# A change to a kernel

A Trainium2 kernel in raw Bass. Each change is traced through the code before it is run; then its result is given, and at the end why.

## The inputs

The reference program's inputs, by name, type and shape:

~~~text
x: float32 [16, 256, 256]
ctx_768: float32 [16, 256, 192]
L0_xattn_ln1_g: float32 [256]
L0_xattn_ln1_b: float32 [256]
L0_xattn_ln2_g: float32 [256]
L0_xattn_ln2_b: float32 [256]
L0_xattn_ln3_g: float32 [256]
L0_xattn_ln3_b: float32 [256]
L0_xattn_sa_wq: float32 [256, 1024]
L0_xattn_sa_wk: float32 [256, 1024]
L0_xattn_sa_wv: float32 [256, 1024]
L0_xattn_sa_wo: float32 [1024, 256]
L0_xattn_sa_bo: float32 [256]
L0_xattn_ca_wq: float32 [256, 1024]
L0_xattn_ca_wk: float32 [192, 1024]
L0_xattn_ca_wv: float32 [192, 1024]
L0_xattn_ca_wo: float32 [1024, 256]
L0_xattn_ca_bo: float32 [256]
L0_xattn_ff_w1: float32 [256, 2048]
L0_xattn_ff_b1: float32 [2048]
L0_xattn_ff_w2: float32 [1024, 256]
L0_xattn_ff_b2: float32 [256]
~~~

## The kernel

This version passes the check below. Parts that the changes do not touch are left out, as marked.

~~~python
from contextlib import ExitStack
import concourse.bass as bass
from concourse import mybir
F32 = mybir.dt.float32
F32R = mybir.dt.float32r
ACT = mybir.ActivationFunctionType
ALU = mybir.AluOpType
AX = mybir.AxisListType
P = 128
B, S, D = 16, 256, 256
DC = 192
H, DH = 16, 64
DA = H * DH
FF = 4 * D
KD = D // P
TT = S // P
PAIRS = H // 2
SLOTS = B * PAIRS
ATT = 2 * SLOTS
XW = TT * D
SCALE = float(DH) ** -0.5
EPS = 1e-5
CH = 1024
HC = CH // 2
NCH = 6
HALF = PAIRS // 2
HOLD = 8
QTR = 4
QUARTERS = (2, 5, 6, 7)
OWN = (slice(0, 64), slice(64, 128))
OTHER = (slice(64, 128), slice(0, 64))
K1, Q1, K2 = range(3)
COPIES = 4
AHEAD = 3
def sequence(n):
    return n if n < B else (n - HOLD) % B
class Slot:
    def __init__(self, c, count, per=1):
        self.c, self.count, self.per = c, count, per
    def has(self, k):
        return 0 <= k < self.count
    def wait(self, eng, sem, k, unit=1, short=0):
        if k > 0:
            eng.wait_ge(sem, k * unit - short)
    def x_cols(self, n, first=0, cols=XW):
        seq = sequence(n) if self.per == 1 else 2 * n
        start = seq % HOLD * XW + first
        return slice(start, start + cols)
def run_slots(first, last, count, body, per=1):
    for c in range(first, last):
        body(Slot(c, count, per))
def block_kernel(nc, x, ctxt, ln1_g, ln1_b, ln2_g, ln2_b, ln3_g, ln3_b, sa_wq, sa_wk, sa_wv, sa_wo,
                 sa_bo, ca_wq, ca_wk, ca_wv, ca_wo, ca_bo, ff_w1, ff_b1, ff_w2, ff_b2, out):
    ctx = ExitStack()
    with ctx:
        def sb(name, shape, dt=F32):
            return ctx.enter_context(nc.sbuf_tensor(name, shape, dt))
        def pb(name, shape):
            return ctx.enter_context(nc.psum_tensor(name, shape, F32))
        def sem(name):
            return ctx.enter_context(nc.semaphore(name))
        WA = sb("WA", [P, NCH, 2, CH], F32R)
        WB = sb("WB", [P, NCH, 2, CH], F32R)
        WO = sb("WO", [P, PAIRS, 2, D], F32R)
        XR = sb("XR", [P, HOLD * XW])
        QKS = sb("QKS", [P, 2, 4, S], F32R)
        HT = sb("HT", [P, 2, 2, KD, S], F32R)
        CT = sb("CT", [P, 2, 3, S], F32R)
        VR = sb("VR", [P, 2, TT, 2, 256], F32R)
        PT = sb("PT", [P, 2, 2 * TT * S])
        PH = sb("PH", [P, 2, 2 * TT * S], F32R)
        PL = sb("PL", [P, 2 * TT * S], F32R)
        RX = sb("RX", [P, 2, 2, 3, S], F32R)
        XN = sb("XN", [P, XW])
        HF = sb("HF", [P, XW])
        RB = sb("RB", [P, 2, S])
        VF = sb("VF", [P, S])
        ON = sb("ON", [P, 2, S])
        OT = sb("OT", [P, 2, TT * P], F32R)
        STG = sb("STG", [P, CH])
        IDN = sb("IDN", [P, P])
        BOUT = sb("BOUT", [P, D])
        LNG = sb("LNG", [P, 3, 2, KD])
        B1 = sb("B1", [P, 2 * FF // P])
        ST6 = sb("ST6", [P, 4, 6])
        MV = sb("MV", [P, 4, 2])
        VE = sb("VE", [P, 4])
        RSTD = sb("RSTD", [P, 4])
        MHALF = sb("MHALF", [P, 4])
        NM = sb("NM", [P, 4])
        DEN = sb("DEN", [P, 2, 4])
        RDEN = sb("RDEN", [P, 32])
        RDT = sb("RDT", [P, 2, 32])
        QKB = pb("QKB", [P, 512])
        VB = pb("VB", [P, 512])
        S1 = pb("S1", [P, 2, 512])
        PTB = pb("PTB", [P, 2, 512])
        PVB = pb("PVB", [P, 512])
        WOP = pb("WOP", [P, 512])
        DS = nc.dram_tensor("denominators", (4, 32, P), F32, kind="Internal").ap()
        def near(n):
            return (XN if n % 2 else HF)[:, :]
        def far(n):
            return (HF if n % 2 else XN)[:, :]
        HS = nc.dram_tensor("rows", (3, P, XW), F32, kind="Internal").ap()
        def raw(n, half):
            if half:
                return XR[:, (2 + n) * XW:(3 + n) * XW]
            if n < 4:
                return PT[:, n // 2, n % 2 * HC:(n % 2 + 1) * HC]
            return STG[:, 0:HC] if n == 4 else RB[:, :, :].rearrange("p a s -> p (a s)")
# ... lines 112 to 118 left out
        d_cx = sem("d_cx")
        d_hs = sem("d_hs")
        d_hl = sem("d_hl")
        d_fs = sem("d_fs")
        d_fl = sem("d_fl")
        d_dup = [sem(f"d_dup{n}") for n in range(2)]
        d_ds = [sem(f"d_ds{n}") for n in range(4)]
        d_rb = [sem(f"d_rb{n}") for n in range(2)]
# ... lines 127 to 130 left out
        s_pw = sem("s_pw")
# ... lines 132 to 150 left out
                self.act_hf = sem("act_hf")
# ... lines 152 to 160 left out
                self.dve_xn = sem("dve_xn")
                self.dve_th = sem("dve_th")
# ... lines 163 to 178 left out
            def __init__(self, n, W):
                self.n, self.W, self.cross = n, W, n == 1
            def h_passes(self, w, par):
                for k in range(KD):
                    for wp, ap in ((0, 0), (0, 1), (1, 0)):
                        yield self.W[:, w + k, wp, :], HT[:, par, ap, k, :]
            def kv_passes(self, w, par):
                if not self.cross:
                    yield from self.h_passes(w, par)
                    return
                for chunk, wp, tile in ((w, 0, 0), (w, 0, 2), (w, 1, 0), (w + 1, 0, 1), (w + 1, 1, 1)):
                    yield self.W[:, chunk, wp, :], CT[:, par, tile, :]
        attentions = (Attention(0, WA), Attention(1, WB))
        def pe_first_rows(e, k, bank):
            e.wait_ge(a.dve_xn, 1)
            for t in range(TT):
                last = e.transpose(bank[:, S + t * P:S + (t + 1) * P],
                                   XN[:, t * D + k * P:t * D + (k + 1) * P], IDN[:, :])
            last.then_inc(a.pe_h, 1)
        def pe_scores(e, sl):
            c = sl.c
            if sl.has(c):
                e.wait_ge(d_dup[c % 2], 16 * COPIES * (c // 2 + 1))
                sl.wait(e, a.act_exp, 2 * c)
                for i in range(2):
                    for qt in range(TT):
                        q = RX[:, c % 2, i, Q1, qt * P:(qt + 1) * P]
                        o = S1[:, i, qt * S:(qt + 1) * S]
                        e.matmul(o, q, RX[:, c % 2, i, K1, :], start=True, stop=False)
                        last = e.matmul(o, q, RX[:, c % 2, i, K2, :], start=False, stop=True)
                    last.then_inc(a.pe_s, 1)
        def pe_slot(e, sl):
# ... lines 211 to 268 left out
            if sl.has(c - 2):
# ... lines 270 to 283 left out
                last.then_inc(a.pe_pv, 1)
        def v_part(v, part):
            vr = VR[:, v // 2 % 2, v % 2, :, :]
            if part == 0:
                return vr.rearrange("p g (h d) -> p g h d", d=DH)[:, :, 0:4:3, :]
            return vr[:, :, DH:DH + P].rearrange("p g (h d) -> p g h d", d=DH)
        def act_first_rows(e, k, bank):
            e.wait_ge(a.pe_h, k + 1)
            e.activation(HF[:, k * S:(k + 1) * S], bank[:, S:2 * S], ACT.Identity,
                         bias=LNG[:, 0, 1, k:k + 1], scale=LNG[:, 0, 0, k:k + 1]).then_inc(a.act_hf, 1)
        def act_gain_bias(e, n, k):
            e.wait_ge(a.dve_th, n)
            h = near(n)[:, k * S:(k + 1) * S]
            e.activation(h, h, ACT.Identity, bias=LNG[:, n // B, 1, k:k + 1],
                         scale=LNG[:, n // B, 0, k:k + 1]).then_inc(a.act_hf, 1)
        def load_turned(e, dst, src, done, *parts):
            for q in parts:
                e.dma_start(dst[q * 32:(q + 1) * 32, :].rearrange("j (b f) -> j b f", b=4),
                            src[:, q * P:(q + 1) * P].rearrange("(b j) f -> j b f", b=4)).then_inc(done, 16)
        def act_load_rows(e, n, *parts):
            e.wait_ge(d_hs, 16 * n)
            e.wait_ge(a.pl_ht, 2 * n)
            if n >= B:
                e.wait_ge(a.pl_ct, 2 * (n - B + 1))
            load_turned(e, far(n), HS[0, :, :], d_hl, *parts)
        def act_load_ctx(e, n, *pieces):
            e.wait_ge(a.dve_th, n - 1)
            src = ctxt[sequence(n), :, :]
            for piece in pieces:
                k, part = divmod(piece, 4)
                col = k * P + (part - k * 2 * (part // 2)) * 32
                e.dma_start(near(n)[part * 32:(part + 1) * 32, k * S:(k + 1) * S].rearrange("j (g i) -> j g i", i=32),
                            src[:, col:col + 32].rearrange("(g j) i -> j g i", j=32)).then_inc(d_cx, 16)
        def act_slot(e, sl):
# ... lines 318 to 330 left out
                if pair in (3, 4):
                    act_gain_bias(e, seq + 1, pair - 3)
            if pair in (3, 4, 5) and sl.has(PAIRS * (seq + 2)) and seq + 2 >= B:
                act_load_ctx(e, seq + 2, *range(3 * (pair - 3), min(3 * (pair - 2), 8)))
            if sl.has(c):
                sl.wait(e, a.pe_t, c - 1)
                sl.wait(e, a.dve_rc, c - 1)
# ... lines 338 to 348 left out
                    e.wait_ge(d_dup[k % 2], 16 * COPIES * (k // 2))
                e.activation(QKS[:, k % 2, 0:2, :], QKB[:, :].rearrange("p (u s) -> p u s", u=2), ACT.Copy) \
                    .then_inc(a.act_hi, 1)
            if ATT - 3 <= c < ATT - 1:
                act_ffn_h(e, 0, c - ATT + 3)
            if sl.has(c - 1):
                s = c - 1
                sl.wait(e, a.pe_t, s + 1)
                sl.wait(e, a.pe_pv, s - 1)
                e.activation(PH[:, s % 2, :], PTB[:, :, :].rearrange("p i n -> p (i n)"), ACT.Copy) \
                    .then_inc(a.act_ph, 1)
            if prepares and pair == 1:
                act_load_rows(e, seq + 1, 2, 3)
        def dve_stats(e, sl, a, n, *tiles):
            for t in tiles or range(TT * sl.per):
                last = e.bn_stats(ST6[:, t, :], XR[:, sl.x_cols(n, t * D, D)])
                if t == TT * sl.per - 1:
                    last.then_inc(a.dve_st, 1)
        def dve_aggregate(e, sl, a, n):
            sl.wait(e, a.dve_st, n + 1)
            for t in range(TT * sl.per):
                last = e.bn_aggr(MV[:, t, :], ST6[:, t, :])
            last.then_inc(a.dve_mv, 1)
        def dve_normalize(e, sl, a, n, dest=None, tiles=()):
            sl.wait(e, a.pl_rs, n + 1)
            for t in tiles or range(TT * sl.per):
                rows = XR[:, sl.x_cols(n, t * D, D)]
                if dest is None:
                    to = XN[:, t * D:(t + 1) * D]
                else:
                    to = dest[t // TT].rearrange("p (a k t i) -> p t k a i", a=4, k=KD, t=TT)[:, t % TT]
                    rows = rows.rearrange("p (k a i) -> p k a i", a=4, k=KD)
                last = e.tensor_scalar(to, rows, MV[:, t, 0:1], RSTD[:, t:t + 1], ALU.subtract, ALU.mult)
                if t == TT * sl.per - 1:
                    last.then_inc(a.dve_xn, 1)
        def dve_turn_rows(e, n):
            e.wait_ge(d_hl, 64 * n)
            e.transpose(near(n).rearrange("p (g b j) -> p g b j", g=2 * TT, b=4),
                        far(n).rearrange("p (b g i) -> p g b i", b=4, g=2 * TT)).then_inc(a.dve_th, 1)
        def dve_turn_ctx(e, n):
            e.wait_ge(d_cx, 128 * (n - B + 1))
            e.wait_ge(a.pl_ht, 2 * n)
            e.transpose(far(n), near(n)).then_inc(a.dve_tc, 1)
        def dve_await_x(e, sl, n):
            if n < B:
                e.wait_ge(d_x[n % HOLD], 16 * (n // HOLD + 1))
            elif n < B + HOLD:
                sl.wait(e, a.dve_xo, sequence(n) + 1)
            else:
                e.wait_ge(d_x[n % HOLD], 16 * 3)
        def dve_p_low(e, s, i):
            cols = slice(i * TT * S, (i + 1) * TT * S)
            e.tensor_tensor(PL[:, cols], PTB[:, i, :], PH[:, s % 2, cols].bitcast(F32),
                            ALU.subtract).then_inc(a.dve_pl, 1)
        def dve_slot(e, sl):
            c = sl.c
# ... lines 405 to 433 left out
            if sl.has(c + AHEAD):
                k = c + AHEAD
                sl.wait(e, a.act_hi, k + 1)
                e.tensor_tensor(QKS[:, k % 2, 2:4, :], QKB[:, :].rearrange("p (u s) -> p u s", u=2),
                                QKS[:, k % 2, 0:2, :].bitcast(F32), ALU.subtract).then_inc(a.dve_lo, 1)
            if prepares and pair == 2:
                dve_turn_rows(e, seq + 1)
# ... lines 441 to 461 left out
        def pool_rstd(e, sl, a, n):
            tiles = TT * sl.per
            sl.wait(e, a.dve_mv, n + 1)
            e.tensor_scalar(VE[:, 0:tiles], MV[:, 0:tiles, 1], EPS, None, ALU.add).then_inc(a.pl_ve, 1)
            sl.wait(e, a.pl_ve, n + 1)
            e.tensor_tensor(RSTD[:, 0:tiles], VE[:, 0:tiles], MHALF[:, 0:tiles], ALU.pow).then_inc(a.pl_rs, 1)
        def pool_add_bias(e, sl, a, n, *tiles):
            sl.wait(e, a.dve_xn, n + 1)
            for t in tiles or range(TT * sl.per):
                xt = XR[:, sl.x_cols(n, t * D, D)]
                last = e.tensor_tensor(xt, xt, BOUT[:, :], ALU.add)
                if t == TT * sl.per - 1:
                    last.then_inc(a.pl_xb, 1)
        def pool_split_h(e, sl, n, k):
            sl.wait(e, a.act_hf, 2 * n + k + 1)
            if n > 1:
                sl.wait(e, a.pe_v, PAIRS * (n - 1))
                sl.wait(e, a.pe_qk, PAIRS * (n - 1))
            h = near(n)[:, k * S:(k + 1) * S]
            e.tensor_copy(HT[:, n % 2, 0, k, :], h).then_inc(a.pl_hh, 1)
            sl.wait(e, a.pl_hh, 2 * n + k + 1)
            e.tensor_tensor(HT[:, n % 2, 1, k, :], h, HT[:, n % 2, 0, k, :].bitcast(F32),
                            ALU.subtract).then_inc(a.pl_ht, 1)
        def pool_split_ctx(e, sl, n, k):
            m, par = n - B, n % 2
# ... lines 487 to 495 left out
            else:
                low = CT[64:128, par, 1, :]
                e.tensor_tensor(low, f[64:128], low.bitcast(F32), ALU.subtract).then_inc(a.pl_ct, 1)
                e.wait_ge(a.pl_ct, 2 * m + 2)
        def pool_split_wo(e, n, load, p):
            e.wait_ge(d_wst, 32 * load)
            k = PAIRS * n + p
            if n:
                e.wait_ge(a.pe_wo, SLOTS - PAIRS + p + 1)
            raw = STG[:, p % HALF * D:(p % HALF + 1) * D]
            e.tensor_copy(WO[:, p, 0, :], raw).then_inc(s_oh, 1)
            e.wait_ge(s_oh, k + 1)
            e.tensor_tensor(WO[:, p, 1, :], raw, WO[:, p, 0, :].bitcast(F32), ALU.subtract).then_inc(s_ow, 1)
        def pool_split_w(e, W, n, load, quarter, done):
            cols = slice(quarter * CH // QTR, (quarter + 1) * CH // QTR)
            k = QTR * (done + n) + quarter
            e.wait_ge(d_wst, 32 * load)
            if done == 0 and n < KD:
                e.tensor_scalar(STG[:, cols], STG[:, cols], SCALE, None, ALU.mult).then_inc(s_sc, 1)
                e.wait_ge(s_sc, k + 1)
            e.tensor_copy(W[:, n, 0, cols], STG[:, cols]).then_inc(s_ph, 1)
            e.wait_ge(s_ph, k + 1)
            e.tensor_tensor(W[:, n, 1, cols], STG[:, cols], W[:, n, 0, cols].bitcast(F32),
                            ALU.subtract).then_inc(s_pw, 1)
        def pool_weights(e, c):
            seq, pair = divmod(c, PAIRS)
# ... lines 522 to 540 left out
        def pool_slot(e, sl):
            c = sl.c
            seq, pair = divmod(c, PAIRS)
            prepares = c >= 0 and sl.has(PAIRS * (seq + 1))
            if sl.has(c):
                sl.wait(e, a.dve_vf, c + 1)
                sl.wait(e, a.pe_pv, c - c % 2 - 2)
                v = VF[:, :].rearrange("p (g h d) -> p g h d", g=2, d=DH)
                e.tensor_copy(v_part(c, 0), v).then_inc(a.pl_vh, 1)
                sl.wait(e, a.pl_vh, c + 1)
                e.tensor_tensor(v_part(c, 1), v, v_part(c, 0).bitcast(F32), ALU.subtract).then_inc(a.pl_v, 1)
            if pair == 7 and sl.has(PAIRS * (seq + 2)) and seq + 2 >= B:
                pool_split_ctx(e, sl, seq + 2, 0)
            if prepares:
                if pair == 0 and seq + 1 >= B:
                    pool_split_ctx(e, sl, seq + 1, 1)
                if pair in (3, 4):
                    pool_split_h(e, sl, seq + 1, pair - 3)
            pool_weights(e, c)
            if prepares and pair in (5, 6):
                if seq + 1 == B and pair == 5:
                    e.wait_ge(d_bo, 32)
                pool_add_bias(e, sl, a, seq + 1, pair - 5)
            if sl.has(c - 3):
                s = c - 3
                sl.wait(e, a.dve_ad, s + 1)
                e.wait_ge(d_rb[s % 2], 32 * (s // 2 + 1))
                e.tensor_tensor(ON[:, s % 2, :], ON[:, s % 2, :], RB[:, s % 2, :], ALU.mult).then_inc(a.pl_or, 1)
                sl.wait(e, a.pl_or, s + 1)
                sl.wait(e, a.pe_wo, s)
                e.tensor_copy(OT[:, 0, :], ON[:, s % 2, :]).then_inc(a.pl_oh, 1)
                sl.wait(e, a.pl_oh, s + 1)
                e.tensor_tensor(OT[:, 1, :], ON[:, s % 2, :], OT[:, 0, :].bitcast(F32),
                                ALU.subtract).then_inc(a.pl_o, 1)
            if pair == 5 and sl.has(PAIRS * (seq + 2)):
                pool_rstd(e, sl, a, seq + 2)
        NCK = B // 2
        FU = NCK * PAIRS
        CW = 2 * S
        class FfnStages:
            def __init__(self):
# ... lines 582 to 589 left out
                self.dve_mv = sem("dve_mv_f")
                self.dve_xn = sem("dve_xn_f")
                self.dve_th = sem("dve_th_f")
                self.dve_ch = sem("dve_ch_f")
                self.dve_ht = sem("dve_ht_f")
                self.dve_xo = sem("dve_xo_f")
                self.pl_ve = sem("pl_ve_f")
                self.pl_rs = sem("pl_rs_f")
                self.pl_xb = sem("pl_xb_f")
        fs = FfnStages()
        RXF = RX[:, :, :, :, :].rearrange("p r i u s -> p (r i u s)")
        FHT = ((RXF[:, 0:KD * CW], RXF[:, KD * CW:2 * KD * CW]), (PH[:, 0, :], PH[:, 1, :]))
        def rounded(chunk, part, k):
            return FHT[chunk % 2][part][:, k * CW:(k + 1) * CW]
        FH = HT[:, :, :, :, :].rearrange("p r a k s -> p (r a k s)") \
            .rearrange("p (r a s) -> p r a s", r=2, a=2)
        FG = PT[:, 0, :].rearrange("p (r s) -> p r s", r=2)
        FV = PT[:, 1, :].rearrange("p (r s) -> p r s", r=2)
        AG = (S1, PTB)
        OB = (QKB, VB)
        ROWS = (XN[:, :], HF[:, :])
        TURNED = (STG[:, 0:CW], STG[:, CW:2 * CW])
        def w1(k, part, col):
            return WA[:, 2 * k + col // CH, part, col % CH:col % CH + P]
        def w2(f, part):
            return WA[:, 4 + f // 4, part, (f % 4) * D:(f % 4 + 1) * D]
        def pe_ffn(e, sl):
            c = sl.c
            chunk, f = c // PAIRS, c % PAIRS
            if sl.has(c):
                if f == 0:
                    sl.wait(e, fs.dve_ht, KD * (chunk + 1))
                sl.wait(e, fs.dve_hf, c - 1)
                if c == 0:
                    e.wait_ge(s_pw, 2 * QTR * NCH)
                    e.wait_ge(a.act_exp, 2 * ATT)
                if c == 1:
                    e.wait_ge(a.dve_pl, 2 * ATT)
                for g in range(2):
                    n = 0
                    for k in range(KD):
                        for wp, ap in ((0, 0), (0, 1), (1, 0)):
                            last = e.matmul(AG[c % 2][:, g, :], w1(k, wp, g * FF + f * P),
                                            rounded(chunk, ap, k), start=n == 0, stop=n == 5)
                            n += 1
                last.then_inc(fs.pe_f1, 1)
            if sl.has(c - 1):
                s = c - 1
                f = s % PAIRS
                sl.wait(e, fs.dve_hl, s + 1)
                for t in range(2 * TT):
                    if f == 0 and t % 2 == 0:
                        sl.wait(e, fs.dve_xo, s, 1, PAIRS // 2 if t == 0 else 0)
                    for n, (hp, wp) in enumerate(((0, 0), (0, 1), (1, 0))):
                        last = e.matmul(OB[t // 2][:, (t % 2) * D:(t % 2 + 1) * D],
                                        FH[:, s % 2, hp, t * P:(t + 1) * P], w2(f, wp),
                                        start=f == 0 and n == 0 and t % 2 == 0,
                                        stop=f == PAIRS - 1 and n == 2, skip_group_check=True)
                last.then_inc(fs.pe_f2, 1)
        def act_ffn_h(e, chunk, k):
            e.wait_ge(fs.dve_th, 2 * (chunk + 1))
            e.activation(ROWS[k], ROWS[k], ACT.Identity, bias=LNG[:, 2, 1, k:k + 1],
                         scale=LNG[:, 2, 0, k:k + 1]).then_inc(fs.act_hf, 1)
        def act_ffn(e, sl):
            c = sl.c
            if sl.has(c):
                f = c % PAIRS
                sl.wait(e, fs.pe_f1, c + 1)
                sl.wait(e, fs.dve_hf, c - 1)
                if c == 0:
                    e.wait_ge(a.pe_t, ATT)
                e.activation(FG[:, c % 2, :], AG[c % 2][:, 1, :], ACT.Gelu,
                             bias=B1[:, PAIRS + f:PAIRS + f + 1]).then_inc(fs.act_g, 1)
            if c >= 0 and c % PAIRS == 5 and sl.has(c + PAIRS):
                for k in range(KD):
                    act_ffn_h(e, c // PAIRS + 1, k)
        def dve_ffn_turn(e, chunk, h):
            e.wait_ge(d_fl, 128 * (chunk + 1))
            for k in range(KD):
                last = e.transpose(ROWS[k][:, h * S:(h + 1) * S].rearrange("p (t b j) -> p t b j", t=TT, b=4),
                                   TURNED[h].rearrange("p (b k t i) -> p k t b i", b=4, k=KD, t=TT)[:, k])
            last.then_inc(fs.dve_th, 1)
        def dve_ffn_split(e, sl, chunk):
            for k in range(KD):
                sl.wait(e, fs.act_hf, KD * chunk + k + 1)
                if k == 0:
                    sl.wait(e, fs.pe_f1, PAIRS * (chunk - 1))
                e.tensor_copy(rounded(chunk, 0, k), ROWS[k]).then_inc(fs.dve_ch, 1)
                sl.wait(e, fs.dve_ch, KD * chunk + k + 1)
                e.tensor_tensor(rounded(chunk, 1, k), ROWS[k], rounded(chunk, 0, k).bitcast(F32),
                                ALU.subtract).then_inc(fs.dve_ht, 1)
        def dve_ffn(e, sl):
            c = sl.c
            chunk, f = c // PAIRS, c % PAIRS
            if c == 0:
                e.wait_ge(a.pe_t, ATT)
                e.wait_ge(a.pe_v, ATT)
                e.wait_ge(a.pe_qk, ATT)
            if sl.has(c):
                r = c % 2
                sl.wait(e, fs.act_g, c + 1)
                e.scalar_tensor_tensor(FV[:, r, :], AG[r][:, 0, :], B1[:, f:f + 1], FG[:, r, :],
                                       ALU.add, ALU.mult).then_inc(fs.dve_hf, 1)
                sl.wait(e, fs.dve_hf, c + 1)
                sl.wait(e, fs.pe_f2, c - 1)
                e.tensor_copy(FH[:, r, 0, :], FV[:, r, :]).then_inc(fs.dve_hh, 1)
                sl.wait(e, fs.dve_hh, c + 1)
                e.tensor_tensor(FH[:, r, 1, :], FV[:, r, :], FH[:, r, 0, :].bitcast(F32),
                                ALU.subtract).then_inc(fs.dve_hl, 1)
            if f == 0 and c > 0:
                sl.wait(e, fs.pe_f2, c)
                sl.wait(e, fs.pl_xb, chunk)
                for h in range(2):
                    cols = sl.x_cols(chunk - 1, h * XW)
                    e.tensor_tensor(XR[:, cols], OB[h][:, :], XR[:, cols], ALU.add) \
                        .then_inc(fs.dve_xo, PAIRS // 2)
            if sl.has(PAIRS * (chunk + 1)):
                if f == 1:
                    if chunk + 1 >= NCK // 2:
                        for r in (2 * chunk + 2, 2 * chunk + 3):
                            e.wait_ge(d_x[r % HOLD], 16 * 4)
                    dve_stats(e, sl, fs, chunk + 1)
                    dve_aggregate(e, sl, fs, chunk + 1)
                if f == 2:
                    dve_normalize(e, sl, fs, chunk + 1, ROWS)
                if f in (4, 5):
                    dve_ffn_turn(e, chunk + 1, f - 4)
                if f == 6:
                    dve_ffn_split(e, sl, chunk + 1)
        def pe_attention_slot(e, sl):
            pe_scores(e, sl)
            pe_slot(e, sl)
        def act_weights(e, n, half):
            e.wait_ge(d_wA[NCH * half + n], 16)
            e.activation(WA[:, n, 0, half * HC:(half + 1) * HC], raw(n, half), ACT.Copy,
                         scale=SCALE if n < KD else 1.0).then_inc(s_whi, 1)
        def dve_weights(e, n, half):
            cols = slice(half * HC, (half + 1) * HC)
            hi = WA[:, n, 0, cols].bitcast(F32)
            e.wait_ge(s_whi, NCH * half + n + 1)
            if n < KD:
                e.scalar_tensor_tensor(WA[:, n, 1, cols], raw(n, half), SCALE, hi, ALU.mult, ALU.subtract) \
                    .then_inc(s_wlo, 1)
            else:
                e.tensor_tensor(WA[:, n, 1, cols], raw(n, half), hi, ALU.subtract).then_inc(s_wlo, 1)
        def act_attention_slot(e, sl):
            act_slot(e, sl)
            if -2 <= sl.c <= 0:
                act_weights(e, 2 * sl.c + 4, 1)
                act_weights(e, 2 * sl.c + 5, 1)
            if sl.c == PAIRS * 2:
                e.wait_ge(d_sm, 16 * 5)
        def dve_attention_slot(e, sl):
            c = sl.c
            dve_slot(e, sl)
            if -2 <= c <= 0:
                dve_weights(e, 2 * c + 4, 1)
                dve_weights(e, 2 * c + 5, 1)
            if c == ATT - 11:
                e.wait_ge(a.dve_xo, B + HOLD + 2)
                dve_stats(e, zero_ffn, fs, 0, 0, 1)
            if c == ATT - 10:
                dve_stats(e, zero_ffn, fs, 0, 2, 3)
            if c == ATT - 9:
                dve_aggregate(e, zero_ffn, fs, 0)
            if c == ATT - 8:
                e.wait_ge(a.pl_ht, 4 * B)
                e.wait_ge(a.pl_ct, 2 * B)
                dve_normalize(e, zero_ffn, fs, 0, ROWS, (0, 1))
            if c == ATT - 7:
                dve_normalize(e, zero_ffn, fs, 0, ROWS, (2, 3))
            if ATT - 5 <= c < ATT - 3:
                dve_ffn_turn(e, 0, c - ATT + 5)
            if c == ATT - 1:
                dve_ffn_split(e, zero_ffn, 0)
        def pool_attention_slot(e, sl):
            pool_slot(e, sl)
            if sl.c == ATT - 9:
                pool_rstd(e, zero_ffn, fs, 0)
        def ffn(eng, slot, first=0):
            run_slots(first, FU + 1, FU, lambda sl: slot(eng, sl), per=2)
# ... lines 771 to 773 left out
        def _(e):
            xv = x.rearrange("b (t p) d -> p b t d", p=P)
            ov = out.rearrange("b (t p) d -> p b t d", p=P)
            XV = XR[:, :].rearrange("p (b t d) -> p b t d", b=HOLD, t=TT)
            def load_gains(n, *gain_and_bias):
                for m, v in enumerate(gain_and_bias):
                    e.dma_start(LNG[:, n, m, :], v.rearrange("(k p) -> p k", p=P),
                                allow_slow_non_contiguous=True).then_inc(d_g1 if n == 0 else d_sm, 16)
            def load_x(src, b):
                e.dma_start(XV[:, b % HOLD, :, :], src[:, b, :, :]).then_inc(d_x[b % HOLD], 16)
            def save_x(b):
                e.dma_start(ov[:, b, :, :], XV[:, b % HOLD, :, :]).then_inc(d_sv[b % HOLD], 16)
            def load_weights(n, half):
                w, k = (sa_wq, sa_wk, sa_wv)[n // KD], n % KD
                e.dma_start(raw(n, half), w[k * P:(k + 1) * P, half * HC:(half + 1) * HC]) \
                    .then_inc(d_wA[NCH * half + n], 16)
            load_x(xv, 0)
            for n in range(NCH):
# ... lines 792 to 795 left out
            def stage(src, dst=STG[:, :]):
                h = P // 2
                for part, rows in ((slice(0, h), src[0]), (slice(h, P), src[1])):
                    e.dma_start(dst[part], rows).then_inc(d_wst, 16)
            def stage_rows(w):
                v = w.rearrange("(g p) n -> p g n", p=P)
                stage((v[0:P // 2], v[P // 2:P]), STG[:, :].rearrange("p (g n) -> p g n", n=D))
            def store_rows(n):
                e.wait_ge(a.dve_xn, n + 1)
                if n > 1:
                    e.wait_ge(d_hl, 64 * (n - 1))
                e.dma_start(HS[0, :, :], near(n)).then_inc(d_hs, 16)
            def store_ffn_rows(chunk):
                e.wait_ge(fs.dve_xn, chunk + 1)
                if chunk:
                    e.wait_ge(d_fl, 128 * chunk)
                for h in range(2):
                    e.dma_start(HS[1 + h, :, :], ROWS[h]).then_inc(d_fs, 16)
            def load_ffn_rows(chunk):
                e.wait_ge(d_fs, 32 * (chunk + 1))
                if chunk:
                    e.wait_ge(fs.dve_th, 2 * chunk)
                else:
                    e.wait_ge(s_pw, 2 * QTR * NCH)
                for h in range(2):
                    load_turned(e, TURNED[h], HS[1 + h, :, :], d_fl, 0, 1, 2, 3)
            half = DA // 2
            def copy_ring(k):
                r, done = k % 2, d_dup[k % 2]
                e.wait_ge(a.dve_lo, k + 1)
                if k >= 2:
                    e.wait_ge(a.pe_s, 2 * (k - 1))
                for i in range(2):
                    e.dma_start(RX[OWN[i], r, i, :, :].bitcast(F32), QKS[OWN[i], r, 0:3, :].bitcast(F32)) \
                        .then_inc(done, 16)
                    e.dma_start(RX[OTHER[i], r, i, K1:Q1 + 1, :].bitcast(F32), QKS[OWN[i], r, 0:4:3, :].bitcast(F32)) \
                        .then_inc(done, 16)
            def save_den(s):
                e.wait_ge(a.dve_rt, s + 1)
                if s >= 4:
                    e.wait_ge(d_rb[s % 2], 32 * ((s - 4) // 2 + 1))
                e.dma_start(DS[s % 4, :, :].rearrange("j (b r) -> b j r", b=4),
                            RDT[:, s % 2, :]).then_inc(d_ds[s % 4], 16)
            def spread_den(s):
                e.wait_ge(d_ds[s % 4], 16 * (s // 4 + 1))
                if s >= 2:
                    e.wait_ge(a.pl_or, s - 1)
                for i in range(2):
                    e.dma_start(RB[OWN[i], s % 2, :],
                                DS[s % 4, TT * i:TT * (i + 1), :].rearrange("t p -> (t p)").partition_broadcast(P // 2)) \
                        .then_inc(d_rb[s % 2], 16)
            def stage_cross(n):
                w, k = (ca_wq, ca_wk, ca_wv)[n // 2], n % 2
                if n % 2 == 0:
                    stage((w[0:P // 2, :], w[P // 2:P, :]))
                elif n == 1:
                    stage((w[P:P + P // 2, :], w[P + P // 2:2 * P, :]))
                else:
                    stage((w[P:DC, :], w[P:DC, :]))
            def stage_ffn(n):
                if n < 4:
                    w = ff_w1[n // 2 * P:(n // 2 + 1) * P, n % 2 * CH:(n % 2 + 1) * CH]
                    stage((w[0:P // 2, :], w[P // 2:P, :]))
                else:
                    stage_rows(ff_w2[(n - 4) * half:(n - 3) * half, :])
            def spill(c):
                seq, pair = divmod(c, PAIRS)
                n = seq - 1
                if n < 0 or n % B >= HOLD:
                    return
                b = sequence(n)
                if pair == 5:
                    e.wait_ge(a.dve_xo, n + 1)
                    save_x(b)
                if pair == 7:
                    e.wait_ge(d_sv[b % HOLD], 16 * (n // B + 1))
                    load_x(xv if n < B else ov, (b + HOLD) % B)
            def weights(c):
# ... lines 874 to 877 left out
                if c == 0:
                    e.wait_ge(s_wlo, NCH)
                    stage_rows(sa_wo[0:half, :])
                if c == 1:
                    e.dma_start(BOUT[:, :], sa_bo.partition_broadcast(P)).then_inc(d_bo, 16)
                if 2 <= c < HOLD:
                    e.wait_ge(s_wlo, 2 * NCH)
                    load_x(xv, c)
                if c == 3:
# ... lines 887 to 892 left out
                if c == PAIRS + 4:
                    e.dma_start(B1[:, :], ff_b1.rearrange("(k p) -> p k", p=P),
                                allow_slow_non_contiguous=True).then_inc(d_sm, 16)
                if pair == 1 and 1 <= seq <= NCH:
                    if seq == 1:
                        e.wait_ge(s_ow, PAIRS)
                    else:
                        e.wait_ge(s_pw, QTR * (seq - 1))
                    stage_cross(seq - 1)
                if c == PAIRS * (NCH + 1) + 1:
                    e.wait_ge(s_pw, QTR * NCH)
                    stage_rows(ca_wo[0:half, :])
                if c == SLOTS - PAIRS - 1:
                    e.wait_ge(a.pl_xb, B)
                    e.dma_start(BOUT[:, :], ca_bo.partition_broadcast(P)).then_inc(d_bo, 16)
                if c == SLOTS + 1:
                    e.wait_ge(s_ow, PAIRS + HALF)
                    stage_rows(ca_wo[half:, :])
                if pair == 1 and B + 1 <= seq <= B + NCH:
                    if seq == B + 1:
                        e.wait_ge(s_ow, 2 * PAIRS)
                    else:
                        e.wait_ge(s_pw, QTR * (NCH + seq - B - 1))
                    stage_ffn(seq - B - 1)
                if pair == 0 and 0 <= seq < 2 * B - 1:
                    store_rows(seq + 1)
                if c == ATT - 6:
                    store_ffn_rows(0)
                if c == ATT - 5:
                    load_ffn_rows(0)
                if c == ATT - PAIRS:
                    e.wait_ge(a.pl_xb, 2 * B)
                    e.dma_start(BOUT[:, :], ff_b2.partition_broadcast(P)).then_inc(d_bo, 16)
            for c in range(-AHEAD, ATT + 2):
                if c >= 2:
                    spread_den(c - 2)
                if 1 <= c <= ATT:
                    save_den(c - 1)
                if 0 <= c - 1 + AHEAD < ATT and c - 1 >= -AHEAD:
                    copy_ring(c - 1 + AHEAD)
                weights(c)
                spill(c)
            for chunk in range(NCK):
                if chunk + 1 < NCK:
                    store_ffn_rows(chunk + 1)
                    load_ffn_rows(chunk + 1)
                e.wait_ge(fs.dve_xo, PAIRS * (chunk + 1))
                for b in (2 * chunk, 2 * chunk + 1):
                    save_x(b)
# ... lines 942 to 948 left out
        def _(e):
            e.memset(IDN[:, :], 0.0).then_inc(s_id0, 1)
            e.memset(MHALF[:, :], -0.5).then_inc(s_ini, 1)
            e.wait_ge(s_id0, 1)
            e.affine_select(out=IDN[:, :], in_=IDN[:, :], compare_op=ALU.not_equal, fill=1.0, base=0,
                            pattern=[[-1, P]], channel_multiplier=1).then_inc(s_id, 1)
            e.wait_ge(s_ini, 1)
            pool_rstd(e, zero, a, 0)
            pool_split_h(e, zero, 0, 0)
            pool_split_h(e, zero, 0, 1)
            pool_rstd(e, zero, a, 1)
            run_slots(0, ATT + 3, ATT, lambda sl: pool_attention_slot(e, sl))
            e.wait_ge(d_bo, 48)
            pool_add_bias(e, zero_ffn, fs, 0)
            for chunk in range(1, NCK):
                pool_rstd(e, zero_ffn, fs, chunk)
                pool_add_bias(e, zero_ffn, fs, chunk)
        @block.scalar
        def _(e):
            for n in range(KD):
                act_weights(e, n, 0)
            e.wait_ge(d_g1, 16 * 2)
            act_first_rows(e, 0, VB)
            act_first_rows(e, 1, PVB)
            for n in range(KD, NCH):
                act_weights(e, n, 0)
            run_slots(-AHEAD, ATT + 1, ATT, lambda sl: act_attention_slot(e, sl))
            for j in range(2):
                act_slot(e, Slot(ATT + 1 + j, ATT))
                act_ffn(e, Slot(j, FU, 2))
            ffn(e, act_ffn, 2)
        @block.vector
        def _(e):
            for r in range(2):
                for i in range(2):
                    e.memset(RX[OTHER[i], r, i, K2, :].bitcast(F32), 0.0).then_inc(s_ring, 1)
            e.memset(RDEN[:, :], 1.0).then_inc(s_ring, 1)
            dve_await_x(e, zero, 0)
            dve_stats(e, zero, a, 0)
            dve_aggregate(e, zero, a, 0)
            dve_normalize(e, zero, a, 0)
            for n in range(NCH):
                dve_weights(e, n, 0)
            run_slots(-AHEAD, ATT + 1, ATT, lambda sl: dve_attention_slot(e, sl))
            for j in range(3):
                dve_slot(e, Slot(ATT + 1 + j, ATT))
                dve_ffn(e, Slot(j, FU, 2))
            e.wait_ge(a.dve_xo, 2 * B)
            ffn(e, dve_ffn, 3)
        @block.tensor
        def _(e):
            e.wait_ge(s_id, 1)
            pe_first_rows(e, 0, VB)
            pe_first_rows(e, 1, PVB)
            e.wait_ge(s_ring, 4)
            run_slots(-AHEAD, ATT, ATT, lambda sl: pe_attention_slot(e, sl))
            for j in range(4):
                pe_slot(e, Slot(ATT + j, ATT))
                pe_ffn(e, Slot(j, FU, 2))
            ffn(e, pe_ffn, 4)
_INS = ['x', 'ctx_768', 'L0_xattn_ln1_g', 'L0_xattn_ln1_b', 'L0_xattn_ln2_g', 'L0_xattn_ln2_b',
# ... lines 1010 to 1013 left out
def kernel(**inputs):
# ... lines 1015 to 1020 left out
    for name in _INS:
        a = _np.ascontiguousarray(inputs[name])
        arrays[f"in_{name}_dram"] = a
        args.append(nc.dram_tensor(f"in_{name}_dram", a.shape, _mybir.dt.from_np(a.dtype),
                                   kind="ExternalInput").ap())
    args.append(nc.dram_tensor("out_dram", (B, S, D), F32, kind="ExternalOutput").ap())
# ... lines 1027 to 1030 left out
~~~

## The check

Each version is built for the chip and then run in the instruction-level simulator with its race detector on. The run must end, and the outputs must be finite and agree with the reference within bounds. A version can fail by a data race, a semaphore race, a deadlock, NaN or inf, wrong values, a read of memory that it has not written, or a refusal by the build. The simulator fills memory that was never written with NaN and refuses most reads of bytes that still belong to an earlier tile. The race detector takes semaphore waits and drains, with what follows from them, as order. Queue order serves between TensorE's matmuls and transposes, except in the row-tile case below; on another engine it does not order a compute instruction's write after an earlier compute instruction's read, whatever the distance. It also counts as data races, when nothing orders them, two engines on one PSUM bank and 32-partition quadrant, reads included; two matmuls from different row tiles of one tiling mode into one bank and quadrant; and two Pool instructions in which different Q7 cores both read or both write the same 16 partitions, the cores being counted from each operand's start partition. A wait on an engine's compute instruction covers its earlier compute instructions. Most reads of SBUF or PSUM bytes last written under another tensor's name are refused, padding included.

## Change 1, to the kernel above

~~~diff
--- before.py
+++ after.py
@@ -331,7 +331,7 @@
                 if pair in (3, 4):
                     act_gain_bias(e, seq + 1, pair - 3)
             if pair in (3, 4, 5) and sl.has(PAIRS * (seq + 2)) and seq + 2 >= B:
-                act_load_ctx(e, seq + 2, *range(3 * (pair - 3), min(3 * (pair - 2), 8)))
+                act_load_ctx(e, seq + 2, *((0,), (3,), (6, 7))[pair - 3])
             if sl.has(c):
                 sl.wait(e, a.pe_t, c - 1)
                 sl.wait(e, a.dve_rc, c - 1)
@@ -349,8 +349,11 @@
                     e.wait_ge(d_dup[k % 2], 16 * COPIES * (k // 2))
                 e.activation(QKS[:, k % 2, 0:2, :], QKB[:, :].rearrange("p (u s) -> p u s", u=2), ACT.Copy) \
                     .then_inc(a.act_hi, 1)
-            if ATT - 3 <= c < ATT - 1:
-                act_ffn_h(e, 0, c - ATT + 3)
+            if ATT - 8 <= c < ATT - 4:
+                load_ffn_rows(e, 0, 2 * (c - ATT + 8) + 1)
+            if c == ATT - 2:
+                act_ffn_h(e, 0, 0)
+                act_ffn_h(e, 0, 1)
             if sl.has(c - 1):
                 s = c - 1
                 sl.wait(e, a.pe_t, s + 1)
@@ -359,6 +362,8 @@
                     .then_inc(a.act_ph, 1)
             if prepares and pair == 1:
                 act_load_rows(e, seq + 1, 2, 3)
+            if pair in (3, 4) and sl.has(PAIRS * (seq + 2)) and seq + 2 >= B:
+                act_load_ctx(e, seq + 2, *((1, 2), (4, 5))[pair - 3])
         def dve_stats(e, sl, a, n, *tiles):
             for t in tiles or range(TT * sl.per):
                 last = e.bn_stats(ST6[:, t, :], XR[:, sl.x_cols(n, t * D, D)])
@@ -379,7 +384,7 @@
                     to = dest[t // TT].rearrange("p (a k t i) -> p t k a i", a=4, k=KD, t=TT)[:, t % TT]
                     rows = rows.rearrange("p (k a i) -> p k a i", a=4, k=KD)
                 last = e.tensor_scalar(to, rows, MV[:, t, 0:1], RSTD[:, t:t + 1], ALU.subtract, ALU.mult)
-                if t == TT * sl.per - 1:
+                if sl.per == 2 and t % TT == TT - 1 or t == TT * sl.per - 1:
                     last.then_inc(a.dve_xn, 1)
         def dve_turn_rows(e, n):
             e.wait_ge(d_hl, 64 * n)
@@ -466,7 +471,7 @@
             sl.wait(e, a.pl_ve, n + 1)
             e.tensor_tensor(RSTD[:, 0:tiles], VE[:, 0:tiles], MHALF[:, 0:tiles], ALU.pow).then_inc(a.pl_rs, 1)
         def pool_add_bias(e, sl, a, n, *tiles):
-            sl.wait(e, a.dve_xn, n + 1)
+            sl.wait(e, a.dve_xn, (n + 1) * sl.per)
             for t in tiles or range(TT * sl.per):
                 xt = XR[:, sl.x_cols(n, t * D, D)]
                 last = e.tensor_tensor(xt, xt, BOUT[:, :], ALU.add)
@@ -590,8 +595,8 @@
                 self.dve_mv = sem("dve_mv_f")
                 self.dve_xn = sem("dve_xn_f")
                 self.dve_th = sem("dve_th_f")
-                self.dve_ch = sem("dve_ch_f")
-                self.dve_ht = sem("dve_ht_f")
+                self.s_hh = sem("s_hh_f")
+                self.s_ht = sem("s_ht_f")
                 self.dve_xo = sem("dve_xo_f")
                 self.pl_ve = sem("pl_ve_f")
                 self.pl_rs = sem("pl_rs_f")
@@ -618,7 +623,7 @@
             chunk, f = c // PAIRS, c % PAIRS
             if sl.has(c):
                 if f == 0:
-                    sl.wait(e, fs.dve_ht, KD * (chunk + 1))
+                    sl.wait(e, fs.s_ht, KD * (chunk + 1))
                 sl.wait(e, fs.dve_hf, c - 1)
                 if c == 0:
                     e.wait_ge(s_pw, 2 * QTR * NCH)
@@ -646,6 +651,15 @@
                                         start=f == 0 and n == 0 and t % 2 == 0,
                                         stop=f == PAIRS - 1 and n == 2, skip_group_check=True)
                 last.then_inc(fs.pe_f2, 1)
+        def load_ffn_rows(e, chunk, *parts):
+            for part in parts:
+                h, q = divmod(part, 4)
+                e.wait_ge(d_fs, 32 * chunk + 16 * (h + 1))
+                if chunk:
+                    e.wait_ge(fs.dve_th, 2 * chunk)
+                else:
+                    e.wait_ge(s_pw, 2 * QTR * NCH)
+                load_turned(e, TURNED[h], HS[1 + h, :, :], d_fl, q)
         def act_ffn_h(e, chunk, k):
             e.wait_ge(fs.dve_th, 2 * (chunk + 1))
             e.activation(ROWS[k], ROWS[k], ACT.Identity, bias=LNG[:, 2, 1, k:k + 1],
@@ -660,11 +674,11 @@
                     e.wait_ge(a.pe_t, ATT)
                 e.activation(FG[:, c % 2, :], AG[c % 2][:, 1, :], ACT.Gelu,
                              bias=B1[:, PAIRS + f:PAIRS + f + 1]).then_inc(fs.act_g, 1)
-            if c >= 0 and c % PAIRS == 5 and sl.has(c + PAIRS):
+            if c >= 0 and c % PAIRS == 6 and sl.has(c + PAIRS):
                 for k in range(KD):
                     act_ffn_h(e, c // PAIRS + 1, k)
         def dve_ffn_turn(e, chunk, h):
-            e.wait_ge(d_fl, 128 * (chunk + 1))
+            e.wait_ge(d_fl, 128 * chunk + 64 * (h + 1))
             for k in range(KD):
                 last = e.transpose(ROWS[k][:, h * S:(h + 1) * S].rearrange("p (t b j) -> p t b j", t=TT, b=4),
                                    TURNED[h].rearrange("p (b k t i) -> p k t b i", b=4, k=KD, t=TT)[:, k])
@@ -674,10 +688,19 @@
                 sl.wait(e, fs.act_hf, KD * chunk + k + 1)
                 if k == 0:
                     sl.wait(e, fs.pe_f1, PAIRS * (chunk - 1))
-                e.tensor_copy(rounded(chunk, 0, k), ROWS[k]).then_inc(fs.dve_ch, 1)
-                sl.wait(e, fs.dve_ch, KD * chunk + k + 1)
+                e.tensor_copy(rounded(chunk, 0, k), ROWS[k]).then_inc(fs.s_hh, 1)
+                sl.wait(e, fs.s_hh, KD * chunk + k + 1)
                 e.tensor_tensor(rounded(chunk, 1, k), ROWS[k], rounded(chunk, 0, k).bitcast(F32),
-                                ALU.subtract).then_inc(fs.dve_ht, 1)
+                                ALU.subtract).then_inc(fs.s_ht, 1)
+        def pool_ffn_split(e, chunk):
+            for k in range(KD):
+                e.wait_ge(fs.act_hf, KD * chunk + k + 1)
+                if k == 0 and chunk > 1:
+                    e.wait_ge(fs.pe_f1, PAIRS * (chunk - 1))
+                e.tensor_copy(rounded(chunk, 0, k), ROWS[k]).then_inc(fs.s_hh, 1)
+                e.wait_ge(fs.s_hh, KD * chunk + k + 1)
+                e.tensor_tensor(rounded(chunk, 1, k), ROWS[k], rounded(chunk, 0, k).bitcast(F32),
+                                ALU.subtract).then_inc(fs.s_ht, 1)
         def dve_ffn(e, sl):
             c = sl.c
             chunk, f = c // PAIRS, c % PAIRS
@@ -711,11 +734,10 @@
                     dve_stats(e, sl, fs, chunk + 1)
                     dve_aggregate(e, sl, fs, chunk + 1)
                 if f == 2:
+                    sl.wait(e, fs.s_ht, KD * (chunk + 1))
                     dve_normalize(e, sl, fs, chunk + 1, ROWS)
                 if f in (4, 5):
                     dve_ffn_turn(e, chunk + 1, f - 4)
-                if f == 6:
-                    dve_ffn_split(e, sl, chunk + 1)
         def pe_attention_slot(e, sl):
             pe_scores(e, sl)
             pe_slot(e, sl)
@@ -745,26 +767,26 @@
             if -2 <= c <= 0:
                 dve_weights(e, 2 * c + 4, 1)
                 dve_weights(e, 2 * c + 5, 1)
-            if c == ATT - 11:
+            if c == ATT - 16:
                 e.wait_ge(a.dve_xo, B + HOLD + 2)
                 dve_stats(e, zero_ffn, fs, 0, 0, 1)
-            if c == ATT - 10:
+            if c == ATT - 15:
                 dve_stats(e, zero_ffn, fs, 0, 2, 3)
-            if c == ATT - 9:
+            if c == ATT - 14:
                 dve_aggregate(e, zero_ffn, fs, 0)
-            if c == ATT - 8:
+            if c == ATT - 11:
                 e.wait_ge(a.pl_ht, 4 * B)
                 e.wait_ge(a.pl_ct, 2 * B)
                 dve_normalize(e, zero_ffn, fs, 0, ROWS, (0, 1))
-            if c == ATT - 7:
+            if c == ATT - 10:
                 dve_normalize(e, zero_ffn, fs, 0, ROWS, (2, 3))
-            if ATT - 5 <= c < ATT - 3:
-                dve_ffn_turn(e, 0, c - ATT + 5)
+            if ATT - 4 <= c < ATT - 2:
+                dve_ffn_turn(e, 0, c - ATT + 4)
             if c == ATT - 1:
                 dve_ffn_split(e, zero_ffn, 0)
         def pool_attention_slot(e, sl):
             pool_slot(e, sl)
-            if sl.c == ATT - 9:
+            if sl.c == ATT - 13:
                 pool_rstd(e, zero_ffn, fs, 0)
         def ffn(eng, slot, first=0):
             run_slots(first, FU + 1, FU, lambda sl: slot(eng, sl), per=2)
@@ -805,20 +827,12 @@
                 if n > 1:
                     e.wait_ge(d_hl, 64 * (n - 1))
                 e.dma_start(HS[0, :, :], near(n)).then_inc(d_hs, 16)
-            def store_ffn_rows(chunk):
-                e.wait_ge(fs.dve_xn, chunk + 1)
-                if chunk:
-                    e.wait_ge(d_fl, 128 * chunk)
-                for h in range(2):
+            def store_ffn_rows(chunk, *hs):
+                for h in hs:
+                    e.wait_ge(fs.dve_xn, 2 * chunk + h + 1)
+                    if chunk:
+                        e.wait_ge(d_fl, 128 * chunk)
                     e.dma_start(HS[1 + h, :, :], ROWS[h]).then_inc(d_fs, 16)
-            def load_ffn_rows(chunk):
-                e.wait_ge(d_fs, 32 * (chunk + 1))
-                if chunk:
-                    e.wait_ge(fs.dve_th, 2 * chunk)
-                else:
-                    e.wait_ge(s_pw, 2 * QTR * NCH)
-                for h in range(2):
-                    load_turned(e, TURNED[h], HS[1 + h, :, :], d_fl, 0, 1, 2, 3)
             half = DA // 2
             def copy_ring(k):
                 r, done = k % 2, d_dup[k % 2]
@@ -893,7 +907,7 @@
                 if c == PAIRS + 4:
                     e.dma_start(B1[:, :], ff_b1.rearrange("(k p) -> p k", p=P),
                                 allow_slow_non_contiguous=True).then_inc(d_sm, 16)
-                if pair == 1 and 1 <= seq <= NCH:
+                if pair == 0 and 1 <= seq <= NCH:
                     if seq == 1:
                         e.wait_ge(s_ow, PAIRS)
                     else:
@@ -908,24 +922,24 @@
                 if c == SLOTS + 1:
                     e.wait_ge(s_ow, PAIRS + HALF)
                     stage_rows(ca_wo[half:, :])
-                if pair == 1 and B + 1 <= seq <= B + NCH:
+                if pair == 0 and B + 1 <= seq <= B + NCH:
                     if seq == B + 1:
                         e.wait_ge(s_ow, 2 * PAIRS)
                     else:
                         e.wait_ge(s_pw, QTR * (NCH + seq - B - 1))
                     stage_ffn(seq - B - 1)
-                if pair == 0 and 0 <= seq < 2 * B - 1:
-                    store_rows(seq + 1)
-                if c == ATT - 6:
-                    store_ffn_rows(0)
-                if c == ATT - 5:
-                    load_ffn_rows(0)
                 if c == ATT - PAIRS:
                     e.wait_ge(a.pl_xb, 2 * B)
                     e.dma_start(BOUT[:, :], ff_b2.partition_broadcast(P)).then_inc(d_bo, 16)
             for c in range(-AHEAD, ATT + 2):
                 if c >= 2:
                     spread_den(c - 2)
+                if c % PAIRS == 0 and 0 <= c < ATT - PAIRS:
+                    store_rows(c // PAIRS + 1)
+                if c in (ATT - 10, ATT - 9):
+                    store_ffn_rows(0, c - ATT + 10)
+                if ATT - 8 <= c < ATT - 4:
+                    load_ffn_rows(e, 0, 2 * (c - ATT + 8))
                 if 1 <= c <= ATT:
                     save_den(c - 1)
                 if 0 <= c - 1 + AHEAD < ATT and c - 1 >= -AHEAD:
@@ -934,8 +948,8 @@
                 spill(c)
             for chunk in range(NCK):
                 if chunk + 1 < NCK:
-                    store_ffn_rows(chunk + 1)
-                    load_ffn_rows(chunk + 1)
+                    store_ffn_rows(chunk + 1, 0, 1)
+                    load_ffn_rows(e, chunk + 1, *range(8))
                 e.wait_ge(fs.dve_xo, PAIRS * (chunk + 1))
                 for b in (2 * chunk, 2 * chunk + 1):
                     save_x(b)
@@ -962,6 +976,7 @@
             pool_add_bias(e, zero_ffn, fs, 0)
             for chunk in range(1, NCK):
                 pool_rstd(e, zero_ffn, fs, chunk)
+                pool_ffn_split(e, chunk)
                 pool_add_bias(e, zero_ffn, fs, chunk)
         @block.scalar
         def _(e):
~~~

### Trace

1. The hunks in order.
   - `act_load_ctx` pieces are redistributed: (0), (3), (6,7) early in the slot, and (1,2), (4,5) late in it (`d_cx`).
   - ACT issues the odd parts of `load_ffn_rows(e, 0, ..)` in slots ATT-8..ATT-5. Both `act_ffn_h` calls move to ATT-2.
   - `dve_xn` of the feed-forward part rises once per half, and `pool_add_bias` waits for `(n + 1) * sl.per`.
   - `dve_ch`/`dve_ht` become `s_hh`/`s_ht`, and Pool splits chunks 1 and up.
   - `load_ffn_rows` waits for `d_fs` per half, and `dve_ffn_turn` waits for `d_fl` per half.
   - The chunk 0 statistics, normalize and turn, and Pool's `pool_rstd`, change slots.
   - `store_ffn_rows` takes halves, `store_rows` moves earlier in SP's iteration, and weight staging moves from pair 1 to pair 0.

2. Context pieces: is each loaded once? Pair 3 gives 0, 1, 2; pair 4 gives 3, 4, 5; pair 5 gives 6, 7. That is eight pieces of 16, so `e.wait_ge(d_cx, 128 * (n - B + 1))` still counts all of them. Every call keeps its `dve_th` wait. This closes.

3. Feed-forward `dve_xn`: `if sl.per == 2 and t % TT == TT - 1 or ...` fires at t = 1 and t = 3, so chunk n ends at 2n+2. `pool_add_bias` waits for 2(n+1), and `store_ffn_rows` waits for 2·chunk+h+1. The attention part (per = 1) still counts n+1. The counts agree.

4. Chunk 0 schedule, ATT = 256. Statistics run in slots 240 and 241, the aggregate in 242, `pool_rstd` in Pool slot 243, and normalize in DVE slots 245 and 246. Could ROWS still hold sequence 31? Slot 245 waits for `a.pl_ht` 64, whose last increment is in Pool slot 244, at pair 4 of sequence 30. Slot 240 waits for `dve_xo` 26, which covers sequences 0 and 1 of the second pass. The waits stand in front of the writes. The attention's own last normalization is in left-out lines of `dve_slot`, so its slot is not settled here.

5. Pool split of chunks 1 to 7: Pool waits for `act_hf` KD·chunk+k+1, and ACT raises that after `dve_th` 2(chunk+1). `s_hh` and `s_ht` reach 2 from DVE for chunk 0, then Pool adds two per chunk. PE waits for 2(chunk+1). DVE at f = 2 waits for `s_ht` 2(chunk+1) before it overwrites ROWS, which covers Pool's reads. Pool then does `pool_add_bias(chunk)`, which DVE needs only at the next chunk's f = 0. No cycle appears in these lines.

6. Stores and `d_fs`. On SP, iteration ATT-10 issues the store of half 0 and iteration ATT-9 that of half 1. Each ends in `.then_inc(d_fs, 16)` on the one semaphore. At ATT-8 SP and ACT run `e.wait_ge(d_fs, 32 * chunk + 16 * (h + 1))` with h = 0, so 16. Does anything make SP see store 0 land before it issues store 1? `store_ffn_rows(0, 1)` waits only for `dve_xn` 2. The other waits of iterations ATT-10 and ATT-9 concern denominators, the ring and spills. Both stores can therefore be in flight at the wait for 16.

7. Can the second store supply that 16? The Trainium skill's DMA page, "Why a DMA increments its semaphore by 16 and not by 1", says that a DMA's engines finish independently and that two DMAs in flight on one semaphore can meet a count early. The same page says that completion is not FIFO per issuing engine. So 16 can be a mixture of increments from the two stores, or all from the half 1 store. The read of HS[1] would then start before HS[1] is written. The old wait was `32 * (chunk + 1)`, which needed every increment; the new one does not. This is followed to a fault.

8. Loads and `d_fl`, chunk 0. SP issues parts 0, 2, 4, 6 and ACT parts 1, 3, 5, 7. Parts 0 to 3 fill `TURNED[0]`, and parts 4 to 7 fill `TURNED[1]`. Each adds 16 to `d_fl`. In DVE slot ATT-4, `e.wait_ge(d_fl, 128 * chunk + 64 * (h + 1))` waits for 64 and then reads `TURNED[0]`. Is part 4 held until parts 0 to 3 are complete? Its waits are `d_fs` 32 and `s_pw` 48; neither names `d_fl`. By then ACT has passed `act_hi` ATT, which it raises in slot ATT-4 after issuing part 7, so all eight loads are issued, on two queues, and ACT's parts 1, 3, 5, 7 may be outstanding. SP's four alone make 64. This is the same fault a second time, across queues.

9. Chunks 1 to 7 behave likewise. `store_ffn_rows(chunk + 1, 0, 1)` issues both stores after `d_fl` 128·chunk. `load_ffn_rows(e, chunk + 1, *range(8))` issues parts 0 to 3 after a partial `d_fs` and then parts 4 to 7 after the full one, with no `d_fl` wait between. DVE at f = 4 waits for 128·chunk+64. From the 64 alone nothing shows that `TURNED[0]` is complete.

10. Does the half turn also overtake a store? `dve_ffn_turn(.., 0)` writes both `ROWS[k]`, while the store of half 1 reads `ROWS[1]`. For chunk 0, ACT has waited for `d_fs` 32 before the `act_hi` that DVE has seen, so that write is ordered. For later chunks the intended parts 0 to 3 follow only the first 16 of `d_fs`, so the write of `ROWS[1]` is not tied to the end of store 1. This is a further data race, met later than step 7.

11. Staging at pair 0 keeps its `s_ow` and `s_pw` waits. Whether `pool_weights` reaches those counts in time stands in left-out lines. `store_rows` keeps its `dve_xn` and `d_hl` waits.

12. Weighing: the partial waits on `d_fs` (16 of 32 outstanding) and `d_fl` (64 of 128 outstanding) can each be met by different increments whatever the timing, and `d_fs` at ATT-8 comes first. The unordered reads of HS and TURNED are consequences of the same waits, which leaves a data race as the second reading. The forecast is a semaphore race.

Verdict before the run: it fails with a semaphore race (chance of passing: 10 in 100).

### Result

The version failed with a semaphore race.

~~~text
SemaphoreRace: SP (I-3518) waits for semaphore $135 d_fs >= 16, which can be met by SP (I-3488) (incremented it to 16) and also by SP (I-3503) (incremented it to 32): on hardware the wait may pass after either.
~~~

## Trying a fix

Steps 6 and 7 found this: SP's wait `d_fs >= 16` (I-3518) can be met by I-3488 or I-3503, the two half stores. Step 8 finds the same slip in `d_fl`. Each half needs its own semaphores; step 10 additionally needs the first turn held for store 1.

~~~diff
--- before.py
+++ after.py
@@ -120,6 +120,6 @@
         d_hs = sem("d_hs")
         d_hl = sem("d_hl")
-        d_fs = sem("d_fs")
-        d_fl = sem("d_fl")
+        d_fs = [sem(f"d_fs{n}") for n in range(2)]
+        d_fl = [sem(f"d_fl{n}") for n in range(2)]
         d_dup = [sem(f"d_dup{n}") for n in range(2)]
         d_ds = [sem(f"d_ds{n}") for n in range(4)]
@@ -655,10 +655,10 @@
             for part in parts:
                 h, q = divmod(part, 4)
-                e.wait_ge(d_fs, 32 * chunk + 16 * (h + 1))
+                e.wait_ge(d_fs[h], 16 * (chunk + 1))
                 if chunk:
                     e.wait_ge(fs.dve_th, 2 * chunk)
                 else:
                     e.wait_ge(s_pw, 2 * QTR * NCH)
-                load_turned(e, TURNED[h], HS[1 + h, :, :], d_fl, q)
+                load_turned(e, TURNED[h], HS[1 + h, :, :], d_fl[h], q)
         def act_ffn_h(e, chunk, k):
             e.wait_ge(fs.dve_th, 2 * (chunk + 1))
@@ -679,5 +679,6 @@
                     act_ffn_h(e, c // PAIRS + 1, k)
         def dve_ffn_turn(e, chunk, h):
-            e.wait_ge(d_fl, 128 * chunk + 64 * (h + 1))
+            e.wait_ge(d_fs[1], 16 * (chunk + 1))
+            e.wait_ge(d_fl[h], 64 * (chunk + 1))
             for k in range(KD):
                 last = e.transpose(ROWS[k][:, h * S:(h + 1) * S].rearrange("p (t b j) -> p t b j", t=TT, b=4),
@@ -832,6 +833,6 @@
                     e.wait_ge(fs.dve_xn, 2 * chunk + h + 1)
                     if chunk:
-                        e.wait_ge(d_fl, 128 * chunk)
-                    e.dma_start(HS[1 + h, :, :], ROWS[h]).then_inc(d_fs, 16)
+                        e.wait_ge(d_fl[h], 64 * chunk)
+                    e.dma_start(HS[1 + h, :, :], ROWS[h]).then_inc(d_fs[h], 16)
             half = DA // 2
             def copy_ring(k):
~~~

Each half adds one store of 16 to `d_fs[h]` and four loads, 64, to `d_fl[h]` per chunk, so every wait needs all outstanding increments. Later increments follow waits on the earlier ones. The `d_fs[1]` wait orders store 1 before both turns and adds no cycle. Two more semaphores are needed. Remaining risk lies in the moved slots and staging, whose partners are partly left out; a pass is likelier than not. Chance of passing: 80 in 100.

The patched version passed the check.

The run confirms the split by half; it was not run on a chip. The patch cures both partial counts and adds more order than needed. "step 10 additionally needs the first turn held for store 1" is false: `d_fl[0]` already shows that store's reads done. The `d_fs[1]` wait, which no run tested alone, gives up overlap of the first turn with that store's completion, nothing else of the change.

## Why change 1 failed

A count below all that is outstanding on a semaphore names no particular DMA: each engine adds its own +1, as the Trainium skill's DMA page says, so engines that are done with both stores can supply the increments of engines that are done with neither. Before the change the wait asked for `32 * (chunk + 1)`, every increment issued. By the page a chip could load HS rows that the store has not yet written; not run there.

The trace in hindsight. Steps 6 and 7 decided it.

Step 7, "or all from the half 1 store": false as a danger. By the DMA page an increment lands only after every earlier write from its engine, so sixteen increments of the later store would imply the earlier store's data had landed. Only the mixture harms.

Step 10, "This is a further data race": false by ring order. For later chunks SP issues parts 0 to 3 behind the half 1 store, and within one ring a later packet's write comes after an earlier packet's read. Both the store (128 partitions) and each load (32) spread over 16 engines, so once all of parts 0 to 3 have landed, the store has read `ROWS[1]`. The patched version waits for `d_fs[1]` as well, so its pass does not test this.

The second fault, step 8's 64 of 128 on `d_fl`, fits the code; the run stopped before it, and the patched version removes it. Steps 4 and 11 left doubts on left-out lines. Step 6 lists spills among the waits of iterations ATT-10 and ATT-9, which is false: there `n` is 29, `n % B` is 13, and `spill` returns without a wait. Step 1, "Both `act_ffn_h` calls move to ATT-2", is false for `k = 1`, which was in that slot before the change. The conclusion does not change.

To carry over. When a wait for all DMAs on a semaphore is split into partial counts, check whether every increment that the wait does not count is ordered after the wait or after the increments that it counts; where one is ordered after neither, give each group its own semaphore or order the later group behind a wait for the earlier one.
